# A change to a kernel

A Trainium2 kernel in raw Bass. Each change is traced through the code before it is run; then its result is given, and at the end why.

## The inputs

From the reference program:

~~~python
kernel_name = 'mk_conv_attn_hybrid_d2_conv_nchw512_r2_014330'
~~~

The reference program's inputs, by name, type and shape:

~~~text
x: float32 [8, 256, 32, 32]
L0_conv_gamma: float32 [1, 256, 1, 1]
L0_conv_w_qkv: float32 [768, 256]
L0_conv_w_out: float32 [256, 256]
L0_conv_cpb_w0: float32 [64, 2]
L0_conv_cpb_b0: float32 [64]
L0_conv_cpb_w1: float32 [64, 64]
L0_conv_cpb_b1: float32 [64]
L0_conv_cpb_w2: float32 [8, 64]
L0_conv_cpb_b2: float32 [8]
L1_attn_W: float32 [256, 768]
L1_attn_b: float32 [768]
L1_ffn_gate_weight: float32 [1, 256, 8]
L1_ffn_experts: float32 [8, 256, 256]
~~~

## The kernel

This version passes the check below. Parts that the changes do not touch are left out, as marked.

~~~python
# ... lines 1 to 5 stand in the diff
    F32, F16, U32 = mybir.dt.float32, mybir.dt.float16, mybir.dt.uint32
    ALU = mybir.AluOpType
    ACT = mybir.ActivationFunctionType
    AX = mybir.AxisListType
    B, C, N = x.shape
    P = 128
    KT = C // P
    NT = N // P
    H, D = 8, C // 8
    G = H * D // P
    HG = H // G
    W = 32
    SIDE = 2 * W - 1
    ROWS = P // W
    ZU = 2 * W - ROWS
    E = gatew.shape[1]
    M = N // E
    WS = 64.0
    W1S = 16.0
    QS = float(D) ** -0.5
    CH = 512
    NC = N // CH
# ... lines 28 to 32 left out
    NB = 8
    KTU = NT
# ... lines 35 to 37 left out
    edram = nc.dram_tensor("rel_embedding_halves", [2 * D, N], F16).ap()
    qk_dram = [nc.dram_tensor(f"query_key_halves_{i}", [B, G, (4, 6)[i], P, N], F16).ap() for i in range(2)]
# ... lines 40 to 45 left out
    with ctx:
# ... lines 47 to 55 left out
        idf = sb("idf", [P, P], F32)
# ... lines 57 to 61 left out
        bias = sb("bias", [P, H, ZU * W], F32)
        zf = bias[:, :, :].rearrange("p h z -> p (h z)")
        PS = ctx.enter_context(nc.psum_tensor("PS", [P, 8, CH], F32))
        def reset(sems):
            nums = sorted(s.num for s in sems)
            first = [n for n in nums if n - 1 not in nums]
            for a, b in zip(first, [n for n in nums if n + 1 not in nums]):
                nc.sync.sem_clear(range(a, b + 1))
            nc.all_engine_barrier()
        turned = ExitStack()
        turned_bias = turned.enter_context(nc.sbuf_tensor("turned_bias", [P, H // 2, SIDE * W], F16))
        mir_in = sem("mir_in")
        with ExitStack() as es:
# ... lines 75 to 157 left out
            def _(pe):
                pe.wait_ge(net_in, 7 * 16)
                for layer, (w_, src, rows) in enumerate(((c_w0, rel, 64), (c_w1, h0, 64), (c_w2, h1, H))):
                    for c in range(NR):
                        n = layer * NR + c
                        if n >= 4:
                            pe.wait_ge(net_act, n - 3)
                        if layer:
                            pe.wait_ge(net_dve, n - NR + 1)
                        nc.tensor.matmul(PS[0:rows, n % 4, 0:RC], w_, src[:, c * RC:(c + 1) * RC],
                                         start=True, stop=True).then_inc(net_mm, 1)
                        if 0 <= n - NR < len(WJ):
                            centre_weights(pe, n - NR)
# ... lines 171 to 200 left out
            def _(pool):
                nc.gpsimd.memset(ones[:], 1.0 / C)
                nc.gpsimd.memset(eps[:], EPS)
                nc.gpsimd.memset(cen[:, 1, :], -1.0 / C).then_inc(centring, 1)
                pool.wait_ge(cst_in, 48)
                pool.wait_ge(centring, 1)
                nc.gpsimd.tensor_tensor(cen[:, 0, :], idf[:], cen[:, 1, :], ALU.add).then_inc(centring, 1)
# ... lines 208 to 243 left out
            reset([net_in, w_in, g_in, cst_in, e_in, net_mm, net_act, net_dve, centring, g_scaled, w_mid, w_high, w_low, tab_out, e_out,
                   e_high, e_low, win_out, mir_high, mir_low, mir_out])
        def batch(dram, b):
# ... lines 247 to 258 stand in the diff
                NV = 2
# ... lines 260 to 280 stand in the diff
                 rot_in, bias_in) = sems
                loaded, x_stored = ([ssem(f"{n}{i}") for i in range(XR)] for n in ("loaded", "x_stored"))
                o_loaded = [ssem(f"o_loaded{i}") for i in range(OR)]
# ... lines 284 to 289 stand in the diff
                    tp = [("tp", c, m) for m in range(2)] if c < NCH else []
                    bc = [("bc", c, 0)] if c < NCH else []
# ... lines 292 to 300 stand in the diff
                    return ("qk", c - 1, 0) if c >= 1 else ("bc", 0, 0)
                roots = {root_at(c): c for c in range(NCH)}
                splits = {split_at(c): c for c in range(NCH)}
                def read_out(name):
                    what, u, m = name
                    if what == "qk":
                        g, w = divmod(m, NQ // G)
                        s = u * G + g
                        if kind == 0:
                            return q_low, 2 * s + w + 1
                        return ((turned, 2 * s + 1), (turned, 2 * s + 2), (q_low, 2 * s + 2))[w]
# ... lines 312 to 318 stand in the diff
                    return u // NC, slice((u % NC) * CH, (u % NC + 1) * CH)
                with nc.Block() as block:
                    @block.sync
                    def _(sp):
                        def load(u):
                            b, tok = place(u)
# ... lines 325 to 351 left out
                        for u in range(-2, NCH):
                            if kind == 1 and u + 2 < NCH:
                                b, tok = place(u + 2)
                                sp.wait_ge(res, KT * (u + 3))
                                sp.dma_start(x1_dram[b, :, :, tok], xin[:, (u + 2) % XR]).then_inc(x_stored[(u + 2) % XR], 16)
                            if kind == 0 and 0 <= u < ROWS:
                                sp.dma_start(bias[u * W:(u + 1) * W, :, :], wdram[:, :, (ROWS - 1 - u) * W:(ROWS - 1 - u + ZU) * W]
                                             ).then_inc(bias_in, 16)
                            if u >= 0:
# ... lines 361 to 371 stand in the diff
                    @block.tensor
                    def _(pe):
                        def product(out, wts, col, halves):
                            n = 0
                            for k in range(KT):
                                for part, s in ((0, 0), (0, 1), (1, 0)):
                                    last = nc.tensor.matmul(out, wts[:, part, k, col:col + P], halves(s, k),
                                                            start=(n == 0), stop=(n == 3 * KT - 1))
                                    n += 1
                            return last
                        def tokens_first(u, out, tok, col):
# ... lines 383 to 397 stand in the diff
                                last = product(ps, wout_p, m * P, lambda s, k: oin[:, u % OR, s, k, :])
                            elif what == "tp":
                                if kind == 1:
# ... lines 401 to 412 left out
                                                            idf[:], start=True, stop=True)
                            elif what == "qk":
                                if m == 0:
# ... lines 416 to 422 stand in the diff
                                                        slice((2 * m + t) * P, (2 * m + t + 1) * P), NQ // G * C)
                            last.then_inc(full, 1)
                    @block.scalar
                    def _(act):
                        def root(c):
                            act.wait_ge(agg, TT * (c + 1))
                            if c >= 2:
                                act.wait_ge(rstd_ok, c - 1)
# ... lines 431 to 444 stand in the diff
                            if what == "qk":
                                g, w = divmod(m, NQ // G)
                                if m == 0 and u >= 2:
                                    act.wait_ge(*is_stored(u - 2))
                                if kind == 0:
                                    act.wait_ge(full, n + 1)
                                    nc.scalar.activation(stg[:, u % 2, g, 2 * w, :], bank(name), ACT.Copy,
                                                         scale=(QS, 1.0)[w] / SC).then_inc(q_high, 1)
# ... lines 453 to 467 left out
                                split(splits[name])
                    @block.gpsimd
# ... lines 470 to 476 stand in the diff
                                pool.wait_ge(r_low, s - 1)
                            nc.gpsimd.tensor_tensor(rf[:, s % 2, :], tf[:, s % 2, 0, :], tf[:, s % 2, 1, :],
                                                    ALU.add).then_inc(added, 1)
                        def turned_low(u, g):
                            s = u * G + g
# ... lines 482 to 487 stand in the diff
                                split(splits[name])
                            if kind == 1 and what == "qk":
                                g, w = divmod(m, NQ // G)
                                if w == 1:
                                    add(u * G + g)
                                if m == NQ // G:
# ... lines 494 to 497 left out
                    def _(dve):
                        def invert(c):
                            dve.wait_ge(std, c + 1)
                            if c >= 2:
                                dve.wait_ge(full, at[("bc", c - 2, 0)] + 1)
                            nc.vector.reciprocal(rs[:, c % 2, :], sd[:, c % 2, :]).then_inc(rstd_ok, 1)
                        if kind == 1:
# ... lines 505 to 510 stand in the diff
                            if what == "proj":
                                dve.wait_ge(full, n + 1)
                                dve.wait_ge(loaded[u % XR], 16 * (u // XR + 1))
# ... lines 514 to 561 left out
                            elif kind == 1:
                                dve.wait_ge(full, n + 1)
                                if u >= 2:
                                    dve.wait_ge(v_stored[u % 2], 16 * (u // 2))
                                nc.vector.scalar_tensor_tensor(
# ... lines 567 to 573 stand in the diff
                    return es.enter_context(nc.semaphore(f"{name}_af"))
                def tile(name, shape, dt):
                    return es.enter_context(nc.sbuf_tensor(f"{name}_af", shape, dt))
                LEAD = 3 * D
                KS = tile("KS", [P, 2, HG, N], F16)
                QS_ = tile("QS", [P, 2, HG, N], F16)
                KM = tile("KM", [P, 2, N], F16)
                QM = tile("QM", [P, 2, 2, N], F16)
                V = tile("V", [P, 2, NT, C // G], F32)
# ... lines 583 to 595 stand in the diff
                NU = NB * UB
                NG = NB * G
                SU = KTU * HG
                NS_ = NU * SU
                MH = HG * TT
# ... lines 601 to 611 stand in the diff
                    for s, plane in ((0, 2), (1, 0)):
                        into = KM[:, q % 2, 0:CH] if s == 0 else QM[:, q % 2, 0, :]
                        sp.dma_start(into, src[:, plane, 0:CH] if s == 0 else src[:, plane, :]).then_inc(stk[q % 2], 16)
# ... lines 615 to 618 left out
                    src = batch(qk_dram[0], b)[:, g].rearrange("a s (j d) n -> d (a s) j n", d=D)
# ... lines 620 to 623 left out
                def load_values(sp, q, b, g):
                    sp.dma_start(V[:, q % 2], batch(v_dram[0], b)[:, :, :, g * C // G:(g + 1) * C // G].rearrange(
                        "a p t c -> (a p) t c")).then_inc(v_in[q % 2], 16)
                def queries(u):
                    return (u // NC) % G, (u % NC) * CH
                def move_maxima(sp, u, jobs):
                    g, first = queries(u)
                    sp.wait_ge(max_read, jobs)
# ... lines 632 to 665 stand in the diff
                DEN = 1
                first_jobs = [(0, 2 * i, 2 * i + 1) for i in range(MH // 2)] + [(0, MH)] + [
                    (1, *ms) for i in range(AHEAD_ - KTU) for ms in (EARLY[i], LATE[i]) if ms]
                early_jobs, late_jobs, job_at, jobs_done = [], [], {}, 0
                for n in range(NU * KTU + DEN + 1):
# ... lines 671 to 675 left out
                    if n % KTU == DEN and n >= KTU:
                        late_jobs[n].append((n // KTU - 1, "den"))
                    for job in early_jobs[n] + late_jobs[n]:
# ... lines 679 to 719 stand in the diff
                        def _(sp):
                            b0 = i_ * NB
                            def store(u):
                                g, first = queries(u)
                                sp.wait_ge(fin, u + 1)
# ... lines 725 to 767 left out
                            def do(jobs):
                                for job in jobs:
                                    u = job[0]
                                    if job[1] == "den":
                                        denominators(job_at[job], u)
                                        continue
                                    if job[1] == 0 and u % NC == 0:
                                        q = u // NC
                                        pe.wait_ge(stk[q % 2], LOADS * ((q + 1) // 2))
                                    max_products(pe, job_at[(u, job[1])], u, job[1:])
# ... lines 778 to 811 left out
                        def _(act):
# ... lines 813 to 817 left out
                            for s in range(NS_ + SU):
# ... lines 819 to 824 left out
                                if n >= PR and j == 0:
# ... lines 826 to 829 left out
                                    else:
                                        act.wait_ge(max_full, job_at[(u, "den")] + 1)
                                act.wait_ge(full, s + 1)
                                nc.scalar.activation(prob[:, n % PR, head, :], score_ps[s % 3], ACT.Exp).then_inc(exps, 1)
                        @block.gpsimd
# ... lines 835 to 841 stand in the diff
                                pool.wait_ge(scaled, u + 1)
                                nc.gpsimd.tensor_copy(oH[:, 0, :], oS[:, u % 2]).then_inc(hi, 1)
                                pool.wait_ge(hi, u + 1)
                                nc.gpsimd.tensor_tensor(oH[:, 1, :], oS[:, u % 2], oH[:, 0, :],
                                                        ALU.subtract).then_inc(fin, 1)
# ... lines 847 to 859 left out
                                if n % KTU == ADDS and n >= KTU:
                                    finish(n // KTU - 1)
# ... lines 862 to 879 stand in the diff
                def ssem(name):
                    return es.enter_context(nc.semaphore(f"{name}_kf"))
                def tile(name, shape, dt):
                    return es.enter_context(nc.sbuf_tensor(f"{name}_kf", shape, dt))
                QHH, KHL, QL, KH1 = range(4)
                LEAD = 2 * D
                stacks = tile("stacks", [P, 2, 4, HG, N], F16)
                V = tile("V", [P, 2, NT, C], F32)
                res_ = tile("res", [P, 2, KT, N], F32)
                row_min = tile("row_min", [P, HG * TT], F32)
                max_row = tile("max_row", [HG * TT, 2, P], F16)
                PR = 4
                o1, o2 = HG * CH * PR, HG * CH * (PR + 2)
                prob = zf[:, 0:o1].rearrange("p (r j n) -> p r j n", r=PR, j=HG)
                acc = zf[:, o1:o2].rearrange("p (r j n) -> p r j n", r=2, j=HG)
                rec = zf[:, o2:o2 + 2 * CH].rearrange("p (r n) -> p r n", r=2)
                oS = tile("oS", [P, 2, CH], F32)
# ... lines 897 to 902 stand in the diff
                UB = G * NC
                NU = NB * UB
# ... lines 905 to 907 left out
                MH = HG * TT
                MJ = MH + 1
                PIECES = 4
                LOADS = 16 * 11
                ADDS = KTU - 3
                sems = [ssem(n) for n in ("stk0", "stk1", "v_in0", "v_in1", "x_in0", "x_in1", "out_st0", "out_st1", "m_in0",
                                          "m_in1", "emb_in", "fill", "max_full", "max_read", "full", "exps", "weighed",
                                          "acc_ok", "den", "recd", "taken", "scaled", "fin")]
# ... lines 916 to 918 left out
                def load_group(sp, q, b, g):
                    src = batch(qk_dram[1], b)[:, g].rearrange("a s (j d) n -> d (a s) j n", d=D)
                    for r, st, s in ((0, QHH, 0), (1, QHH, 2), (2, QHH, 0), (3, QHH, 2), (0, QL, 1), (1, QL, 3), (0, KH1, 4)):
                        sp.dma_start(stacks[r * D:(r + 1) * D, q % 2, st], src[:, s]).then_inc(stk[q % 2], 16)
                    for r, c, s in ((0, 0, 4), (2, 0, 5), (0, 1, 5), (2, 1, 4)):
                        keys = slice(c * CH, (c + 1) * CH)
                        sp.dma_start(stacks[r * D:(r + 1) * D, q % 2, KHL, :, keys], src[:, s, :, keys]).then_inc(stk[q % 2], 16)
                def load_values(sp, n, b):
                    sp.dma_start(V[:, n % 2], batch(v_dram[1], b).rearrange("a p t c -> (a p) t c")).then_inc(v_in[n % 2], 16)
# ... lines 928 to 931 left out
                def move_maxima(sp, u, jobs):
                    slot, first = queries(u)
                    sp.wait_ge(max_read, jobs)
# ... lines 935 to 961 stand in the diff
                step_jobs = []
                for n in range(NU * KTU):
                    u, i = divmod(n + AHEAD_, KTU)
                    step_jobs.append(([(u - 1, MH)] if i == 0 else []) + [(u, 2 * i), (u, 2 * i + 1)])
                job_at, jobs_done = {}, 0
                for n in range(NU * KTU):
# ... lines 968 to 1012 stand in the diff
                        @block.sync
                        def _(sp):
# ... lines 1015 to 1149 left out
                        def _(dve):
                            def reciprocal(u, piece):
                                dve.wait_ge(den, u + 1)
                                if u >= 2:
                                    dve.wait_ge(scaled, u - 1)
                                c = slice(piece * CH // PIECES, (piece + 1) * CH // PIECES)
                                nc.vector.reciprocal(rec[:, u % 2, c], den_ps[:, c]).then_inc(recd, 1)
                            for n in range(NU * KTU + REC + PIECES):
                                if n < NU * KTU:
                                    for u, m in step_jobs[n]:
                                        max_reduce(dve, job_at[(u, m)], u, m)
                                u, piece = n // KTU - 1, n % KTU - REC
# ... lines 1162 to 1172 stand in the diff
            NE_ = KT * E * C // CH
            GR, RR, FR, OR = 8, 8, 4, 3
            with ExitStack() as es:
                def ssem(name):
                    return es.enter_context(nc.semaphore(f"{name}_t"))
                def tile(name, shape, dt):
                    return es.enter_context(nc.sbuf_tensor(f"{name}_t", shape, dt))
# ... lines 1180 to 1184 left out
                xh = tile("xh", [P, 3, KT, CH], F16)
                xl = tile("xl", [P, 3, KT, CH], F16)
# ... lines 1187 to 1191 left out
                one = tile("one", [P, P], F32)
                cen = tile("cen", [P, 2, P], F32)
                part = tile("part", [P, BE], F32)
# ... lines 1195 to 1207 left out
                G_ = tile("G", [P, BE, RW], F32)
# ... lines 1209 to 1582 left out
    B, C, HH, WW = a["x"].shape
    N, H = HH * WW, 8
    D = C // H
# ... lines 1586 to 1605 left out
    data = {
        "x": con(a["x"].reshape(B, C, N)),
        "gamma": con(a["L0_conv_gamma"].reshape(-1, 128).T),
        "wqkv": wqkv, "wout": wout, "w1q": w1q, "b1cols": b1cols, "b1v": b1v,
        "gatew": con(a["L1_ffn_gate_weight"][0]), "experts": con(a["L1_ffn_experts"]),
        "relt": relt,
# ... lines 1612 to 1623 left out
~~~

## The check

Each version is built for the chip and then run in the instruction-level simulator with its race detector on. The run must end, and the outputs must be finite and agree with the reference within bounds. A version can fail by a data race, a semaphore race, a deadlock, NaN or inf, wrong values, a read of memory that it has not written, or a refusal by the build. The simulator fills memory that was never written with NaN and refuses most reads of bytes that still belong to an earlier tile. The race detector takes semaphore waits and drains, with what follows from them, as order. Queue order serves between TensorE's matmuls and transposes, except in the row-tile case below; on another engine it does not order a compute instruction's write after an earlier compute instruction's read, whatever the distance. It also counts as data races, when nothing orders them, two engines on one PSUM bank and 32-partition quadrant, reads included; two matmuls from different row tiles of one tiling mode into one bank and quadrant; and two Pool instructions in which different Q7 cores both read or both write the same 16 partitions, the cores being counted from each operand's start partition. A wait on an engine's compute instruction covers its earlier compute instructions. Most reads of SBUF or PSUM bytes last written under another tensor's name are refused, padding included.

## Change 1, to the kernel above

~~~diff
--- before.py
+++ after.py
@@ -1,5 +1,6 @@
 import concourse.bass as bass
 from concourse import mybir
+from collections import namedtuple
 from contextlib import ExitStack
 def build(nc, x, gamma, wqkv, wout, w1q, b1cols, b1v, gatew, experts, relt, cw0, cb0, cw1, cb1, cw2, cb2,
           ident, rot, etab, out):
@@ -247,12 +248,19 @@
             return dram[bass.ds(b, 1)]
         TT = CH // P
         NCH = B * NC
-        def token_phase(kind):
+        Early = namedtuple("Early", "rooms sems jobs after load_tables load_tokens fill product reduce move loaded")
+        def token_phase(kind, rooms, early):
             with ExitStack() as es:
                 def ssem(name):
                     return es.enter_context(nc.semaphore(f"{name}_{kind}"))
                 def tile(name, shape, dt):
                     return es.enter_context(nc.sbuf_tensor(f"{name}_{kind}", shape, dt))
+                used = [0] * len(rooms)
+                def roomy(words, dt, axes, **sizes):
+                    i = [u + words <= r.shape[1] for u, r in zip(used, rooms)].index(True)
+                    flat = rooms[i][:, used[i]:used[i] + words]
+                    used[i] += words
+                    return (flat if dt is F32 else flat.bitcast(dt)).rearrange(axes, **sizes)
                 NQ = (2 * G, 3 * G)[kind]
                 NP = (0, KT)[kind]
                 STG = (4, 6)[kind]
@@ -260,21 +268,24 @@
                 wp = (wqkv_p, w1_p)[kind]
                 SC = (WS, W1S)[kind]
                 XR, OR = 4, 3
-                xin = tile("xin", [P, XR, KT, CH], F32)
-                xn = tile("xn", [P, 2, KT, CH], F32)
-                xh = tile("xh", [P, 3, KT, CH], F16)
-                xl = tile("xl", [P, 3, KT, CH], F16)
+                xin = roomy(XR * KT * CH, F32, "p (r k n) -> p r k n", r=XR, k=KT)
                 st6 = tile("st6", [P, 2, TT, 6], F32)
                 mv = tile("mv", [P, 2, TT, 2], F32)
                 sd = tile("sd", [P, 2, TT], F32)
                 rs = tile("rs", [P, 2, TT], F32)
-                stg = tile("stg", [P, 2, G, STG, CH], F16)
-                vst = tile("vst", [P, 2, TT, C], F32)
+                stg = roomy(G * STG * CH, F16, "p (r g s n) -> p r g s n", r=2, g=G, s=STG)
+                if kind == 0:
+                    xn = roomy(2 * KT * CH, F32, "p (r k n) -> p r k n", r=2, k=KT)
+                    xh, xl = (roomy(KT * CH, F16, "p (r k n) -> p r k n", r=2, k=KT) for _ in range(2))
+                    vst = roomy(2 * TT * C, F32, "p (r t c) -> p r t c", r=2, t=TT)
                 if kind == 1:
-                    oin = tile("oin", [P, OR, 2, KT, CH], F16)
-                    rots = tile("rots", [P, 2, N], F32)
-                    tf = tile("tf", [P, 2, 2, CH], F32)
-                    rf = tile("rf", [P, 2, CH], F32)
+                    oin = roomy(OR * KT * CH, F16, "p (r s k n) -> p r s k n", r=OR, s=2, k=KT)
+                    tf = roomy(4 * CH, F32, "p (r t n) -> p r t n", r=2, t=2)
+                    xn = tile("xn", [P, 2, KT, CH], F32)
+                    xh, xl = (tile(n, [P, 2, KT, CH], F16) for n in ("xh", "xl"))
+                    vst = tile("vst", [P, 2, TT, C], F32)
+                    rots = roomy(2 * N, F32, "p (t n) -> p t n", t=2)
+                    rf = roomy(2 * CH, F32, "p (r n) -> p r n", r=2)
                 sems = [ssem(n) for n in ("full", "res", "bn", "agg", "std", "rstd_ok", "scaled", "high", "low", "q_high",
                                           "q_low", "turned", "added", "r_high", "r_low", "vals", "rot_in", "bias_in")]
                 (full, res, bn, agg, std, rstd_ok, scaled, high, low, q_high, q_low, turned, added, r_high, r_low, vals,
@@ -284,6 +295,9 @@
                 stored, v_stored = ([ssem(f"{n}{i}") for i in range(2)] for n in ("stored", "v_stored"))
                 sems += loaded + x_stored + o_loaded + stored + v_stored
                 order = []
+                RING = 6
+                jobs = list(enumerate(early.jobs))
+                PER = -(-len(jobs) // (NCH - early.after - 1))
                 for u in range(-2, NCH):
                     c = u + 2
                     proj = [("proj", c, m) for m in range(NP)] if c < NCH else []
@@ -292,9 +306,18 @@
                     qk = [("qk", u, m) for m in range(NQ)] if u >= 0 else []
                     v = [("v", u, m) for m in range(NV)] if u >= 0 else []
                     last_qk = NQ - 1
-                    order += (qk[0:2] + tp + qk[2:] + v[0:1] + bc + v[1:],
+                    steps = (qk[0:2] + tp + qk[2:] + v[0:1] + bc + v[1:],
                               qk[0:3] + proj + qk[3:last_qk] + tp + qk[last_qk:] + v[0:1] + bc + v[1:])[kind]
-                at = {n: i for i, n in enumerate(order)}
+                    some = [("max", n, job) for n, job in jobs[:PER]] if u > early.after else []
+                    jobs = jobs[len(some):]
+                    for n, name in enumerate(steps):
+                        order.append(name)
+                        if some and n % (len(steps) // PER) == len(steps) // PER - 1:
+                            order.append(some.pop(0))
+                    order += some
+                assert not jobs
+                at = {n: i for i, n in enumerate(n for n in order if n[0] != "max")}
+                ring = list(at)
                 def root_at(c):
                     return ("qk", c - 2, NQ - 1) if c >= 2 else ("bc", c, 0)
                 def split_at(c):
@@ -312,7 +335,7 @@
                     return {"proj": (res, KT * u + m + 1), "tp": (bn, TT * u + 2 * (m + 1)), "bc": (scaled, u + 1),
                             "v": (vals, NV * u + m + 1)}[what]
                 def bank(name):
-                    return PS[:, at[name] % 8, :]
+                    return PS[:, at[name] % RING, :]
                 def is_stored(u):
                     return stored[u % 2], 16 * G * (u // 2 + 1)
                 def place(u):
@@ -361,11 +384,21 @@
                                 store(u)
                             if u + 2 + ahead - 1 >= ahead and u + 1 + ahead < NCH:
                                 load(u + 1 + ahead)
+                            if u == 0:
+                                early.load_tables(sp)
+                            if u == early.after - 1:
+                                for n in range(NC):
+                                    sp.wait_ge(*is_stored(n))
+                                    sp.wait_ge(v_stored[n % 2], 16)
+                                early.load_tokens(sp)
+                            if u == NCH - 2:
+                                early.move(sp)
                         if kind == 0:
                             sp.wait_ge(bias_in, 16 * ROWS)
                         for u in range(NCH - 2, NCH):
                             sp.wait_ge(*is_stored(u))
                             sp.wait_ge(v_stored[u % 2], 16 * (u // 2 + 1))
+                        early.loaded(sp)
                         if kind == 1:
                             for u in range(NCH - XR, NCH):
                                 sp.wait_ge(x_stored[u % XR], 16 * (u // XR + 1))
@@ -383,15 +416,18 @@
                             n = 0
                             for k in range(KT):
                                 for src, part in ((xh, 0), (xh, 1), (xl, 0)):
-                                    last = nc.tensor.matmul(out, src[:, u % 3, k, tok], wp[:, part, k, col:col + C],
+                                    last = nc.tensor.matmul(out, src[:, u % 2, k, tok], wp[:, part, k, col:col + C],
                                                             start=(n == 0), stop=(n == 3 * KT - 1))
                                     n += 1
                             return last
                         for name in order:
                             what, u, m = name
+                            if what == "max":
+                                early.product(pe, u, m)
+                                continue
                             n = at[name]
-                            if n >= 8:
-                                pe.wait_ge(*read_out(order[n - 8]))
+                            if n >= RING:
+                                pe.wait_ge(*read_out(ring[n - RING]))
                             ps = bank(name)
                             if what == "proj":
                                 pe.wait_ge(o_loaded[u % OR], 16 * (u // OR + 1))
@@ -416,7 +452,7 @@
                                     pe.wait_ge(high, u + 1)
                                     pe.wait_ge(low, u + 1)
                                 w, g = m % (NQ // G), m // (NQ // G)
-                                last = product(ps, wp, w * C + g * P, lambda s, k: (xh, xl)[s][:, u % 3, k, :])
+                                last = product(ps, wp, w * C + g * P, lambda s, k: (xh, xl)[s][:, u % 2, k, :])
                             else:
                                 for t in range(2):
                                     last = tokens_first(u, ps[:, t * C:(t + 1) * C],
@@ -431,14 +467,16 @@
                             nc.scalar.activation(sd[:, c % 2, :], mv[:, c % 2, :, 1], ACT.Sqrt, bias=eps[:]).then_inc(std, 1)
                         def split(c):
                             act.wait_ge(scaled, c + 1)
-                            if c >= 3:
-                                act.wait_ge(full, at[("v", c - 3, NV - 1)] + 1)
-                            nc.scalar.copy(xh[:, c % 3], xn[:, c % 2]).then_inc(high, 1)
+                            if c >= 2:
+                                act.wait_ge(full, at[("v", c - 2, NV - 1)] + 1)
+                            nc.scalar.copy(xh[:, c % 2], xn[:, c % 2]).then_inc(high, 1)
                         def turned_high(u, g):
                             act.wait_ge(added, u * G + g + 1)
                             nc.scalar.copy(stg[:, u % 2, g, 2, :], rf[:, (u * G + g) % 2, :]).then_inc(r_high, 1)
                         for name in order:
                             what, u, m = name
+                            if what == "max":
+                                continue
                             n = at[name]
                             if name in roots:
                                 root(roots[name])
@@ -470,7 +508,7 @@
                     def _(pool):
                         def split(c):
                             pool.wait_ge(high, c + 1)
-                            nc.gpsimd.tensor_tensor(xl[:, c % 3], xn[:, c % 2], xh[:, c % 3], ALU.subtract).then_inc(low, 1)
+                            nc.gpsimd.tensor_tensor(xl[:, c % 2], xn[:, c % 2], xh[:, c % 2], ALU.subtract).then_inc(low, 1)
                         def add(s):
                             pool.wait_ge(turned, 2 * (s + 1))
                             if s >= 2:
@@ -482,6 +520,7 @@
                             pool.wait_ge(r_high, s + 1)
                             nc.gpsimd.tensor_tensor(stg[:, u % 2, g, 3, :], rf[:, s % 2, :], stg[:, u % 2, g, 2, :],
                                                     ALU.subtract).then_inc(r_low, 1)
+                        early.fill(pool)
                         for name in order:
                             what, u, m = name
                             if name in splits:
@@ -505,6 +544,11 @@
                             dve.wait_ge(rot_in, 16)
                         for name in order:
                             what, u, m = name
+                            if what == "max":
+                                if u == 0 and kind == 0:
+                                    dve.wait_ge(bias_in, 16 * ROWS)
+                                early.reduce(dve, u, m)
+                                continue
                             n = at[name]
                             if name in roots:
                                 invert(roots[name])
@@ -567,7 +611,7 @@
                                     out=vst[:, u % 2, 2 * m:2 * m + 2, :], in0=bank(name).rearrange("p (t c) -> p t c", t=2),
                                     scalar=1.0 / SC, in1=bvb[:].unsqueeze(1).broadcast_to([P, 2, C]), op0=ALU.mult,
                                     op1=ALU.add).then_inc(vals, 1)
-                reset(sems)
+                reset(sems + early.sems)
         def attention_first():
             with ExitStack() as es:
                 def ssem(name):
@@ -583,13 +627,16 @@
                 row_min = tile("row_min", [P, HG * TT], F32)
                 max_row = tile("max_row", [HG * TT, 2, P], F16)
                 PR = 4
-                prob = tile("prob", [P, PR, HG, CH], F32)
-                acc = tile("acc", [P, 2, HG, CH], F32)
-                rec = tile("rec", [P, 2, CH], F32)
-                oS = tile("oS", [P, 2, CH], F32)
+                o1, o2 = PR * HG * CH, (PR + 2) * HG * CH
+                room = tile("room", [P, o2 + 4 * CH], F32)
+                prob = room[:, 0:o1].rearrange("p (r j n) -> p r j n", r=PR, j=HG)
+                acc = room[:, o1:o2].rearrange("p (r j n) -> p r j n", r=2, j=HG)
+                rec = room[:, o2:o2 + 2 * CH].rearrange("p (r n) -> p r n", r=2)
+                oS = room[:, o2 + 2 * CH:o2 + 4 * CH].rearrange("p (r n) -> p r n", r=2)
                 oH = tile("oH", [P, 2, CH], F16)
                 den_w = tile("den_w", [P, D], F32)
                 max_ps = [PS[:, 2 * i:2 * i + 2, :].rearrange("p a n -> p (a n)") for i in range(2)]
+                early_ps = [PS[:, 6:8, :].rearrange("p a n -> p (a n)")]
                 score_ps = [PS[:, 4 + i, :] for i in range(3)]
                 out_ps = PS[:, 7, :]
                 UB = G * NC
@@ -601,11 +648,12 @@
                 MJ = MH + 1
                 LOADS = 16 * 12
                 ADDS = KTU - 3
+                PIECES = 4
                 sems = [ssem(n) for n in ("stk0", "stk1", "v_in0", "v_in1", "out_st", "m_in0", "m_in1", "fill",
-                                          "max_full", "max_read", "full", "exps", "weighed", "acc_ok", "taken",
+                                          "max_full", "max_read", "full", "exps", "weighed", "acc_ok", "recd", "taken",
                                           "scaled", "hi", "fin")]
                 (stk0, stk1, v_in0, v_in1, out_st, m_in0, m_in1, fill, max_full, max_read,
-                 full, exps, weighed, acc_ok, taken, scaled, hi, fin) = sems
+                 full, exps, weighed, acc_ok, recd, taken, scaled, hi, fin) = sems
                 stk, v_in, m_in = (stk0, stk1), (v_in0, v_in1), (m_in0, m_in1)
                 def load_group(sp, q, b, g):
                     src = batch(qk_dram[0], b)[:, g].rearrange("a s p n -> (a p) s n")
@@ -632,34 +680,34 @@
                     for j in range(HG):
                         sp.dma_start(QS_[LEAD:LEAD + 1, g, j, first:first + CH].rearrange("p (t n) -> p t n", n=P),
                                      max_row[j * TT:(j + 1) * TT, u % 2, :]).then_inc(m_in[u % 2], 16)
-                def max_products(pe, n, u, ms):
+                def max_products(pe, n, u, ms, max_ps=max_ps):
                     g, first = queries(u)
                     if ms[0] == MH:
                         pe.wait_ge(max_read, n)
-                        nc.tensor.transpose(max_ps[n % 2][0:HG * TT, 0:P], row_min[:], idf[:]).then_inc(max_full, 1)
+                        nc.tensor.transpose(max_ps[n % len(max_ps)][0:HG * TT, 0:P], row_min[:], idf[:]).then_inc(max_full, 1)
                         return
-                    if n + len(ms) >= 3:
-                        pe.wait_ge(max_read, n + len(ms) - 2)
+                    if n + len(ms) > len(max_ps):
+                        pe.wait_ge(max_read, n + len(ms) - len(max_ps))
                     for c in range(NC):
                         for i, m in enumerate(ms):
                             t, j = divmod(m, HG)
                             r = (j + 2 * c) % HG * D
-                            last = nc.tensor.matmul(max_ps[(n + i) % 2][:, c * CH:(c + 1) * CH],
+                            last = nc.tensor.matmul(max_ps[(n + i) % len(max_ps)][:, c * CH:(c + 1) * CH],
                                                     QM[r:r + D, g, c, first + t * P:first + (t + 1) * P],
                                                     KM[r:r + D, g, c * CH:(c + 1) * CH], start=True, stop=True)
                             if c == NC - 1:
                                 last.then_inc(max_full, 1)
-                def max_reduce(dve, n, u, m):
+                def max_reduce(dve, n, u, m, max_ps=max_ps):
                     g, first = queries(u)
                     dve.wait_ge(max_full, n + 1)
                     if m < MH:
                         t, j = divmod(m, HG)
                         z = (ZU - W - ROWS * (first // P + t)) * W
                         nc.vector.tensor_tensor_reduce(
-                            out=max_ps[n % 2], in0=max_ps[n % 2], in1=bias[:, g * HG + j, z:z + N], scale=-1.0, scalar=3.0e38,
+                            out=max_ps[n % len(max_ps)], in0=max_ps[n % len(max_ps)], in1=bias[:, g * HG + j, z:z + N], scale=-1.0, scalar=3.0e38,
                             op0=ALU.add, op1=ALU.min, accum_out=row_min[:, j * TT + t:j * TT + t + 1]).then_inc(max_read, 1)
                     else:
-                        nc.vector.tensor_copy(max_row[:, u % 2, :], max_ps[n % 2][0:HG * TT, 0:P]).then_inc(max_read, 1)
+                        nc.vector.tensor_copy(max_row[:, u % 2, :], max_ps[n % len(max_ps)][0:HG * TT, 0:P]).then_inc(max_read, 1)
                 AHEAD_ = KTU + 2
                 EARLY = ((), (1,), (), (), (), (), (11,), ())
                 LATE = ((0,), (2, 3), (4, 5), (6,), (7, 8), (9, 10), (12, 13), (14, 15))
@@ -679,41 +727,34 @@
                         for m in job[1:]:
                             job_at[(job[0], m)] = jobs_done
                             jobs_done += 1
-                with nc.Block() as block:
-                    @block.sync
-                    def _(sp):
-                        load_group(sp, 0, 0, 0)
-                        load_values(sp, 0, 0, 0)
-                        sp.wait_ge(stk0, LOADS)
-                        sp.wait_ge(v_in0, 16)
-                        sp.wait_ge(mir_in, 64)
-                        sp.wait_ge(fill, 7)
-                        move_maxima(sp, 0, MJ)
-                        sp.wait_ge(m_in0, 16 * HG)
-                    @block.tensor
-                    def _(pe):
+                def load_tokens(sp):
+                    load_group(sp, 0, 0, 0)
+                    load_values(sp, 0, 0, 0)
+                def fill_rows(pool):
+                    for n, (t_, value) in enumerate(((den_w[:], 1.0), (words(KS[LEAD:P]), 0.0), (words(QS_[LEAD:P]), 0.0),
+                                                     (KS[LEAD:LEAD + 1], 1.0))):
+                        nc.gpsimd.memset(t_, value).then_inc(fill, 1)
+                        pool.wait_ge(fill, n + 1)
+                def words(t_):
+                    return t_.rearrange("p q j n -> p (q j n)").bitcast(F32)
+                def first_product(pe, n, job):
+                    if n == 0:
                         pe.wait_ge(stk0, LOADS)
-                        n = 0
-                        for job in first_jobs:
-                            max_products(pe, n, job[0], job[1:])
-                            n += len(job) - 1
-                    @block.gpsimd
-                    def _(pool):
-                        nc.gpsimd.memset(den_w[:], 1.0).then_inc(fill, 1)
-                        pool.wait_ge(fill, 1)
-                        for q in range(2):
-                            nc.gpsimd.memset(KS[LEAD:P, q], 0.0).then_inc(fill, 1)
-                            nc.gpsimd.memset(QS_[LEAD:P, q], 0.0).then_inc(fill, 1)
-                            pool.wait_ge(fill, 3 * q + 3)
-                            nc.gpsimd.memset(KS[LEAD:LEAD + 1, q], 1.0).then_inc(fill, 1)
-                    @block.vector
-                    def _(dve):
-                        n = 0
-                        for job in first_jobs:
-                            for m in job[1:]:
-                                max_reduce(dve, n, job[0], m)
-                                n += 1
-                reset(sems)
+                    max_products(pe, n, job[0], job[1:], early_ps)
+                def first_reduce(dve, n, job):
+                    max_reduce(dve, n, *job, early_ps)
+                def first_move(sp):
+                    sp.wait_ge(fill, 4)
+                    move_maxima(sp, 0, MJ)
+                def all_loaded(sp):
+                    sp.wait_ge(stk0, LOADS)
+                    sp.wait_ge(v_in0, 16)
+                    sp.wait_ge(mir_in, 64)
+                    sp.wait_ge(m_in0, 16 * HG)
+                    sp.wait_ge(max_read, len(singles))
+                singles = [(job[0], m) for job in first_jobs for m in job[1:]]
+                yield Early((room[:, :],), sems, singles, 3, lambda sp: None, load_tokens, fill_rows, first_product, first_reduce,
+                            first_move, all_loaded)
                 with nc.Fori(0, B // NB) as i_:
                     with nc.Block() as block:
                         @block.sync
@@ -835,7 +876,7 @@
                         def _(pool):
                             def finish(u):
                                 pool.wait_ge(taken, u + 1)
-                                pool.wait_ge(max_read, job_at[(u, "den")] + 1)
+                                pool.wait_ge(recd, PIECES * (u + 1))
                                 nc.gpsimd.tensor_tensor(oS[:, u % 2], oS[:, u % 2], rec[:, u % 2, :], ALU.mult).then_inc(scaled, 1)
                                 if u >= 1:
                                     pool.wait_ge(out_st, 16 * u)
@@ -862,18 +903,30 @@
                             finish(NU - 1)
                         @block.vector
                         def _(dve):
-                            def reciprocal(n, u):
+                            def take_sums(n, u):
                                 dve.wait_ge(max_full, n + 1)
                                 if u >= 2:
                                     dve.wait_ge(scaled, u - 1)
-                                nc.vector.reciprocal(rec[:, u % 2, :], max_ps[n % 2][:, 0:CH]).then_inc(max_read, 1)
-                            for n in range(NU * KTU + DEN + 1):
-                                for job in early_jobs[n] + late_jobs[n]:
+                                nc.vector.tensor_copy(rec[:, u % 2, :], max_ps[n % 2][:, 0:CH]).then_inc(max_read, 1)
+                            def reciprocal(u, piece):
+                                dve.wait_ge(max_read, job_at[(u, "den")] + 1)
+                                c = slice(piece * CH // PIECES, (piece + 1) * CH // PIECES)
+                                nc.vector.reciprocal(rec[:, u % 2, c], rec[:, u % 2, c]).then_inc(recd, 1)
+                            def do(jobs):
+                                for job in jobs:
                                     for m in job[1:]:
                                         if m == "den":
-                                            reciprocal(job_at[job], job[0])
+                                            take_sums(job_at[job], job[0])
                                         else:
                                             max_reduce(dve, job_at[(job[0], m)], job[0], m)
+                            for n in range(NU * KTU + DEN + 1 + PIECES):
+                                if n < len(early_jobs):
+                                    do(early_jobs[n])
+                                u, piece = n // KTU - 1, n % KTU - DEN - 1
+                                if u >= 0 and 0 <= piece < PIECES:
+                                    reciprocal(u, piece)
+                                if n < len(late_jobs):
+                                    do(late_jobs[n])
                     reset(sems)
         def attention_keys_first():
             with ExitStack() as es:
@@ -897,6 +950,7 @@
                 oN = tile("oN", [P, CH], F32)
                 den_w = tile("den_w", [P, D], F32)
                 max_ps = [PS[:, 2 * i:2 * i + 2, :].rearrange("p a n -> p (a n)") for i in range(2)]
+                early_ps = [PS[:, 6:8, :].rearrange("p a n -> p (a n)")]
                 score_ps = [PS[:, 4 + i, :] for i in range(2)]
                 out_ps = PS[:, 6, :]
                 den_ps = PS[:, 7, :]
@@ -935,27 +989,27 @@
                     for j in range(HG):
                         sp.dma_start(stacks[LEAD:LEAD + 1, slot, QL, j, first:first + CH].rearrange("p (t n) -> p t n", n=P),
                                      max_row[j * TT:(j + 1) * TT, u % 2, :]).then_inc(m_in[u % 2], 16)
-                def max_product(pe, n, u, m):
+                def max_product(pe, n, u, m, max_ps=max_ps):
                     slot, first = queries(u)
                     if m == MH:
                         pe.wait_ge(max_read, n)
-                        nc.tensor.transpose(max_ps[n % 2][0:HG * TT, 0:P], row_min[:], idf[:]).then_inc(max_full, 1)
+                        nc.tensor.transpose(max_ps[n % len(max_ps)][0:HG * TT, 0:P], row_min[:], idf[:]).then_inc(max_full, 1)
                         return
-                    if n >= 2:
-                        pe.wait_ge(max_read, n - 1)
+                    if n >= len(max_ps):
+                        pe.wait_ge(max_read, n + 1 - len(max_ps))
                     j, t = divmod(m, TT)
                     for c in range(NC):
                         half = slice(2 * D * c, 2 * D * (c + 1))
-                        last = nc.tensor.matmul(max_ps[n % 2][:, c * CH:(c + 1) * CH],
+                        last = nc.tensor.matmul(max_ps[n % len(max_ps)][:, c * CH:(c + 1) * CH],
                                                 stacks[half, slot, QHH, j, first + t * P:first + (t + 1) * P],
                                                 stacks[half, slot, KHL, j, c * CH:(c + 1) * CH], start=True, stop=True)
                     last.then_inc(max_full, 1)
-                def max_reduce(dve, n, u, m):
+                def max_reduce(dve, n, u, m, max_ps=max_ps):
                     dve.wait_ge(max_full, n + 1)
                     if m < MH:
-                        nc.vector.tensor_reduce(row_min[:, m:m + 1], max_ps[n % 2], AX.X, ALU.min).then_inc(max_read, 1)
+                        nc.vector.tensor_reduce(row_min[:, m:m + 1], max_ps[n % len(max_ps)], AX.X, ALU.min).then_inc(max_read, 1)
                     else:
-                        nc.vector.tensor_scalar(max_row[:, u % 2, :], max_ps[n % 2][0:HG * TT, 0:P], -1.0 / (W1S * W1S), None,
+                        nc.vector.tensor_scalar(max_row[:, u % 2, :], max_ps[n % len(max_ps)][0:HG * TT, 0:P], -1.0 / (W1S * W1S), None,
                                                 ALU.mult).then_inc(max_read, 1)
                 AHEAD_ = KTU + 2
                 first_jobs = [(0, m) for m in range(MJ)] + [(1, m) for m in range(2 * (AHEAD_ - KTU))]
@@ -968,45 +1022,43 @@
                     for job in step_jobs[n]:
                         job_at[job] = jobs_done
                         jobs_done += 1
-                with nc.Block() as block:
-                    @block.sync
-                    def _(sp):
-                        for q in range(2):
-                            for r, c, s in ((1, 0, 0), (3, 0, 1), (1, 1, 1), (3, 1, 0)):
-                                sp.dma_start(stacks[r * D:(r + 1) * D, q, KHL, :, c * CH:(c + 1) * CH],
-                                             edram[s * D:(s + 1) * D, c * CH:(c + 1) * CH].unsqueeze(1).broadcast_to([D, HG, CH])
-                                             ).then_inc(emb_in, 16)
-                            if q == 0:
-                                load_group(sp, 0, 0, 0)
-                        for q in range(2):
-                            sp.dma_start(stacks[D:2 * D, q, KH1], edram[0:D, :].unsqueeze(1).broadcast_to([D, HG, N])
+                def load_tables(sp):
+                    for q in range(2):
+                        for r, c, s in ((1, 0, 0), (3, 0, 1), (1, 1, 1), (3, 1, 0)):
+                            sp.dma_start(stacks[r * D:(r + 1) * D, q, KHL, :, c * CH:(c + 1) * CH],
+                                         edram[s * D:(s + 1) * D, c * CH:(c + 1) * CH].unsqueeze(1).broadcast_to([D, HG, CH])
                                          ).then_inc(emb_in, 16)
-                        load_values(sp, 0, 0)
-                        sp.wait_ge(stk0, LOADS)
-                        sp.wait_ge(v_in0, 16)
-                        sp.wait_ge(fill, 7)
-                        move_maxima(sp, 0, MJ)
-                        sp.wait_ge(m_in0, 16 * HG)
-                    @block.tensor
-                    def _(pe):
+                        sp.dma_start(stacks[D:2 * D, q, KH1], edram[0:D, :].unsqueeze(1).broadcast_to([D, HG, N])
+                                     ).then_inc(emb_in, 16)
+                def load_tokens(sp):
+                    load_group(sp, 0, 0, 0)
+                    load_values(sp, 0, 0)
+                def fill_rows(pool):
+                    zeros = [(words(stacks[LEAD:P, q, st]), 0.0) for q in range(2) for st in (QL, KH1)]
+                    ones_ = [(stacks[LEAD:LEAD + 1, q, KH1], W1S * W1S) for q in range(2)]
+                    for n, (t_, value) in enumerate([(den_w[:], 1.0)] + zeros + ones_):
+                        nc.gpsimd.memset(t_, value).then_inc(fill, 1)
+                        pool.wait_ge(fill, n + 1)
+                def words(t_):
+                    return t_.rearrange("p j n -> p (j n)").bitcast(F32)
+                def first_product(pe, n, job):
+                    if n == 0:
                         pe.wait_ge(emb_in, 16 * 10)
                         pe.wait_ge(stk0, LOADS)
-                        for n, (u, m) in enumerate(first_jobs):
-                            max_product(pe, n, u, m)
-                    @block.gpsimd
-                    def _(pool):
-                        nc.gpsimd.memset(den_w[:], 1.0).then_inc(fill, 1)
-                        pool.wait_ge(fill, 1)
-                        for q in range(2):
-                            nc.gpsimd.memset(stacks[LEAD:P, q, QL], 0.0).then_inc(fill, 1)
-                            nc.gpsimd.memset(stacks[LEAD:P, q, KH1], 0.0).then_inc(fill, 1)
-                            pool.wait_ge(fill, 3 * q + 3)
-                            nc.gpsimd.memset(stacks[LEAD:LEAD + 1, q, KH1], W1S * W1S).then_inc(fill, 1)
-                    @block.vector
-                    def _(dve):
-                        for n, (u, m) in enumerate(first_jobs):
-                            max_reduce(dve, n, u, m)
-                reset(sems)
+                    max_product(pe, n, *job, early_ps)
+                def first_reduce(dve, n, job):
+                    max_reduce(dve, n, *job, early_ps)
+                def first_move(sp):
+                    sp.wait_ge(fill, 7)
+                    move_maxima(sp, 0, MJ)
+                def all_loaded(sp):
+                    sp.wait_ge(stk0, LOADS)
+                    sp.wait_ge(v_in0, 16)
+                    sp.wait_ge(emb_in, 16 * 10)
+                    sp.wait_ge(m_in0, 16 * HG)
+                    sp.wait_ge(max_read, len(first_jobs))
+                yield Early((zf, res_[:].rearrange("p r k n -> p (r k n)")), sems, first_jobs, 3, load_tables, load_tokens, fill_rows, first_product, first_reduce,
+                            first_move, all_loaded)
                 DEN, REC, TAKE, FIN = 2, 3, 1, 4
                 with nc.Fori(0, B // NB) as i_:
                     with nc.Block() as block:
@@ -1162,11 +1214,13 @@
                                 if u >= 0 and 0 <= piece < PIECES:
                                     reciprocal(u, piece)
                     reset(sems)
-        token_phase(0)
-        attention_first()
-        turned.close()
-        token_phase(1)
-        attention_keys_first()
+        for kind, attention in enumerate((attention_first, attention_keys_first)):
+            stages = attention()
+            early = next(stages)
+            token_phase(kind, early.rooms, early)
+            next(stages, None)
+            if kind == 0:
+                turned.close()
         def tail():
             BE, HB_, RW, CHK = B * E, B // 2, C + 1, B * NC
             NF = BE // 2
~~~

### Trace

1. Hunks in diff order.
   - `namedtuple` import.
   - `token_phase(kind, rooms, early)` gets `roomy`, which carves `xin`, `stg`, `oin`, `tf`, `rots`, `rf` and, for kind 0, `xn`, `xh`, `xl`, `vst` from rooms. `xh`/`xl` go from 3 slots to 2.
   - `order` gains `("max", n, job)` entries. `RING = 6` replaces 8 PSUM banks, and `at`/`ring` skip the max entries.
   - Sync gains `load_tables`, `load_tokens`, `move`, `loaded`.
   - PE, DVE and Pool gain `product`, `reduce`, `fill`. ACT skips max entries.
   - `reset(sems + early.sems)`.
   - `attention_first`: `room`, `early_ps` on banks 6 and 7, sem `recd`, an `Early` yield in place of the first block, reciprocal split into a copy and four pieces.
   - `attention_keys_first`: the same kind of yield.
   - The driver loop resumes generators.

2. Sizes. A bank of CH=512 holds `t * C` for t in 0..1, and N is 1024, so C=256, KT=2, D=32, G=2, HG=4, TT=4, NC=2, NT=KTU=8. `NB = 8` gives NCH >= 16.

3. Does everything fit the rooms? Kind 0 room: 12288+2048 = 14336 words. Taken: xin 4096, stg 2·4·512=4096, xn 2048, xh 1024, xl 1024, vst 2048, which is 14336 exactly. Each half-precision view has twice its words: xh 2·2·512 = 2048 halves. Kind 1: `zf` has 8·60·32 = 15360 words; xin 4096, stg 6144, oin 3072, tf 2048 make 15360. `rots` 2048 and `rf` 1024 go to `res_` (4096). All fit.

4. SBUF total. During kind 0, attention tiles are KS 16384, QS_ 16384, KM 4096, QM 8192, V 8192, row_min 64, max_row 512, room 57344, oH 2048, den_w 128: 113344 bytes. bias 61440 and turned_bias 16128 give 190912, the same total `attention_first` had before. The token extras st6 192, mv 64, sd 32, rs 32 make 191232. Kind 1: stacks 65536, V 16384, res_ 16384, row_min 64, max_row 512, oS 4096, oN 2048, den_w 128 = 105152. xn 8192, xh+xl 8192, vst 8192 and 320 give 130048, with bias 191488, turned_bias being closed. Growth over a peak that passed is 576 bytes. Some global tiles are left out; the visible weights are about 16 KiB, against about 212,800−191488, some 21,300 spare. No shortage shows.

5. Order list. Kind 0 jobs: 16 + 1 + (1,0),(1,1),(1,2),(1,3) = 21. Kind 1: 17+4 = 21. With NCH=16, PER = ceil(21/12) = 2; u=4..15 gives 24 places. With nine steps, 9//2=4 places jobs after n=3 and 7. At the last two u the step list is shorter, and `order += some` catches leftovers. The assert holds. Larger NCH gives PER 1 from 32 on, 21 <= 28.

6. Ring of six. `bank` uses 0..5, `early_ps` 6..7, so tokens and maxima share no bank. PE op n waits `read_out(ring[n - RING])`, an earlier op whose reader consumes names in order. Do readers need a later PE op? ACT's `split(c)` waits `at[("v", c - 2, NV - 1)] + 1` while it stands at `("qk", c-1, 0)`, and v of c−2 ends the previous step. No cycle.

7. Two-slot xh. Split 2 writes slot 0 after v(0,1), the last PE reader of chunk 0. Pool's xl write waits `high`, which follows that. PE, ACT and Pool all use `% 2`. Closed.

8. Early products, single buffer. Job n=0 waits `stk0`. Job n=1: `n + len(ms) > 1`, waits max_read 1. Job 16 (transpose) waits 16. Job 20 waits 20. `max_reduce` n waits max_full n+1. Kind 0 row tiles change from job to job (`(j + 2 * c) % HG * D`) into bank 6. The next job's wait passes through DVE's wait on max_full, raised by the last matmul of the earlier job, so the row tiles are ordered. row_min column 0, rewritten by job 17, follows the transpose through max_full 18. PE and DVE never share banks 6/7 unordered.

9. Is bias there? The DVE branch `if u == 0 and kind == 0` unpacks u as the job number, so job 0 waits 64 on `bias_in`. Sync issues those loads at u=0..3 without needing a max job. In kind 1 bias is only space.

10. Data for `load_tokens`: sync at u=2, after store(2), waits `is_stored(0)` = 32 on stored[0]. Could store(2) meet that wait in place of store(0)? ACT waits `is_stored(u - 2)` before writing stg for u=2, and store(2) follows that, so 32 was reached by store(0) alone. v_stored[0] is guarded likewise in kind 1 (`v_stored[u % 2], 16 * (u // 2)`); the kind 0 line is left out. Chunks 0 and 1 are batch 0. Later stores touch other batches.

11. Fill and move. Kind 0 fills four, `fill >= 4`. Kind 1 fills 1+4+2=7. Pool waits after each memset, so the row-LEAD overwrite and differing Q7 cores are ordered. Kind 1 stacks: QL/KH1 rows 64..127 from memset, rows below from DMA; emb_in is 2·(4+1)=10 DMAs, waited as 160; stk0 is 7+4=11. The move at u=NCH−2 waits max_read 17. Job 16 sits at u=12 for NCH=16, or u=20 for NCH=32, and needs no later sync work. No hang.

12. Reset. All early DMA counts (stk0, v_in0, m_in0, emb_in, mir_in) are waited in `all_loaded`, max_read 21 too, so clearing early.sems follows them. The loop then starts from zero as its own resets leave it.

13. Split reciprocal. `take_sums` at n%8==1 (late), pieces at n%8 = 2..5, Pool's `finish` at 5 waits recd 4(u+1). Piece reads wait `job_at[(u, "den")] + 1`, so the same-engine read after write is covered. Rewriting rec[u%2] waits scaled u−1, which follows Pool's recd wait and therefore the in-place DVE reads. Last unit: pieces at NU·8+2..+5, and the range ends at +6. Could finish block DVE's step 5? Pieces there precede the late jobs, and PE's scores and weighing there need exps only; ACT runs up to four probabilities ahead of Pool. Part of ACT and Pool waits are left out, but no printed line closes a cycle. `recd` is in both the list and the tuple (19 names).

14. Generators. Both yields carry 11 values for 11 fields. Tiles of the attention phase outlive the token phase, and turned_bias closes only after kind 0's attention. Stack order holds. Room and bias keep one tensor name across views, so no foreign-name read arises. `res_` as rots/rf ends before the loop, behind the reset barrier.

15. Weighing. The riskiest accesses are the early maxima in banks 6 and 7 amid token work, closed by `pe.wait_ge(max_read, n + len(ms) - len(max_ps))` with RING 6, and the SBUF reuse, which fits by exact room sums and is ordered by the reset barrier. Residual doubt lies in hidden global sizes and hidden waits. The forecast is that the version passes.

Verdict before the run: it passes the check (chance of passing: 82 in 100).

### Result

The version passed the check. It also gave the right result on a Trainium2 chip.

## Why change 1 passed

A near version failed with a data race:

~~~text
RaceCondition: Serialization hazard (Pool instruction with Q7 core 6 writing SBUF partitions 96-111 then Pool instruction with Q7 core 0 writing SBUF partitions 96-111): the earlier instruction is Pool instruction #13 and engine Pool is only synchronized with Pool instructions through #11 when the current instruction issues; two Q7 cores both reading, or both writing, the same 16 SBUF partitions at the same time can corrupt data and hang the Pool engine (seen on trn2 hardware). Make the Pool engine wait for the earlier instruction's completion before it issues the current one.
Earlier instruction:
[cut]
~~~

From that version to this one:

~~~diff
--- before.py
+++ after.py
@@ -521,10 +521,9 @@
                             nc.gpsimd.tensor_tensor(stg[:, u % 2, g, 3, :], rf[:, s % 2, :], stg[:, u % 2, g, 2, :],
                                                     ALU.subtract).then_inc(r_low, 1)
+                        early.fill(pool)
                         for name in order:
                             what, u, m = name
                             if name in splits:
                                 split(splits[name])
-                            if what == "v" and m == NV - 1:
-                                early.fill(pool, u)
                             if kind == 1 and what == "qk":
                                 g, w = divmod(m, NQ // G)
@@ -732,13 +731,11 @@
                     load_group(sp, 0, 0, 0)
                     load_values(sp, 0, 0, 0)
-                def fill_rows(pool, u):
-                    if u == 0:
-                        nc.gpsimd.memset(den_w[:], 1.0).then_inc(fill, 1)
-                    if 1 <= u <= 4:
-                        nc.gpsimd.memset((KS, QS_)[u % 2][LEAD:P, (u - 1) // 2], 0.0).then_inc(fill, 1)
-                    if u == 5:
-                        pool.wait_ge(fill, 5)
-                        for q in range(2):
-                            nc.gpsimd.memset(KS[LEAD:LEAD + 1, q], 1.0).then_inc(fill, 1)
+                def fill_rows(pool):
+                    for n, (t_, value) in enumerate(((den_w[:], 1.0), (words(KS[LEAD:P]), 0.0), (words(QS_[LEAD:P]), 0.0),
+                                                     (KS[LEAD:LEAD + 1], 1.0))):
+                        nc.gpsimd.memset(t_, value).then_inc(fill, 1)
+                        pool.wait_ge(fill, n + 1)
+                def words(t_):
+                    return t_.rearrange("p q j n -> p (q j n)").bitcast(F32)
                 def first_product(pe, n, job):
                     if n == 0:
@@ -748,5 +745,5 @@
                     max_reduce(dve, n, *job, early_ps)
                 def first_move(sp):
-                    sp.wait_ge(fill, 7)
+                    sp.wait_ge(fill, 4)
                     move_maxima(sp, 0, MJ)
                 def all_loaded(sp):
@@ -1037,13 +1034,12 @@
                     load_group(sp, 0, 0, 0)
                     load_values(sp, 0, 0)
-                def fill_rows(pool, u):
-                    if u == 0:
-                        nc.gpsimd.memset(den_w[:], 1.0).then_inc(fill, 1)
-                    if 1 <= u <= 4:
-                        nc.gpsimd.memset(stacks[LEAD:P, (u - 1) // 2, (KH1, QL)[u % 2]], 0.0).then_inc(fill, 1)
-                    if u == 5:
-                        pool.wait_ge(fill, 5)
-                        for q in range(2):
-                            nc.gpsimd.memset(stacks[LEAD:LEAD + 1, q, KH1], W1S * W1S).then_inc(fill, 1)
+                def fill_rows(pool):
+                    zeros = [(words(stacks[LEAD:P, q, st]), 0.0) for q in range(2) for st in (QL, KH1)]
+                    ones_ = [(stacks[LEAD:LEAD + 1, q, KH1], W1S * W1S) for q in range(2)]
+                    for n, (t_, value) in enumerate([(den_w[:], 1.0)] + zeros + ones_):
+                        nc.gpsimd.memset(t_, value).then_inc(fill, 1)
+                        pool.wait_ge(fill, n + 1)
+                def words(t_):
+                    return t_.rearrange("p j n -> p (j n)").bitcast(F32)
                 def first_product(pe, n, job):
                     if n == 0:
~~~

The easiest place to break was the join between the `LEAD` memsets and other Pool work. The message gives the rule: two Pool instructions in which different Q7 cores write the same 16 partitions need a wait on completion between them.

`KS[LEAD:P]` and `QS_[LEAD:P]` start at partition 96 (`LEAD = 3 * D`), so core 0 writes 96-111. An operand starting at partition 0, such as `split`'s `xl[:, c % 2]` or `den_w[:]`, has core 6 write 96-111.

The near version called `early.fill(pool, u)` inside the `for name in order` loop, after the last `v`. Its memsets for `1 <= u <= 4` had no wait before them. The message shows that join: core 6, then core 0, on 96-111, with Pool synchronized only through #11 while the earlier instruction was #13. The earlier one is likely `split`'s subtraction, since the text is cut.

Here `early.fill(pool)` runs once before the loop, and `pool.wait_ge(fill, n + 1)` follows every memset. That orders `den_w` before the first `LEAD` memset, and the last `LEAD` memset before the first `split`. `fill_rows` in `attention_keys_first`, with `LEAD = 2 * D` = 64, has the same form. Its near form had the same gap (not run separately). `first_move` waits for `fill` 4, the new count of memsets.

The trace in hindsight. The forecast was right. Step 11 decided it: "Pool waits after each memset", which orders the differing Q7 cores. It named memset against memset and left the join with the first `split` unsaid; the last of those waits covers that too. Step 15 ranked banks 6 and 7 and the SBUF reuse as riskiest, while the near version fell on the Pool join.

The recounts agree: 14336 and 15360 words, 191488 bytes, 21 jobs, 19 semaphores, 11 fields.

Step 4's 16 KiB of weights rests on left-out declarations, as do step 10's kind 0 `v_stored` line and part of the waits in step 13. The pass settles space, deadlock and those waits for the checker.

To carry over. When memsets that start above partition 0 are moved in among other Pool instructions, count the Q7 cores from each operand's start partition and look for a completion wait both before the first memset and after the last.
